# A change to a kernel

A Trainium2 kernel in raw Bass. Each change is traced through the code before it is run; then its result is given, and at the end why.

## The inputs

The reference program's inputs, by name, type and shape:

~~~text
r_bottom_output: float32 [512, 128]
ids: int32 [512, 26]
tbl_0: float32 [125000, 128]
tbl_1: float32 [1000, 128]
tbl_2: float32 [1000, 128]
tbl_3: float32 [12500, 128]
tbl_4: float32 [1000, 128]
tbl_5: float32 [1000, 128]
tbl_6: float32 [12500, 128]
tbl_7: float32 [1250, 128]
tbl_8: float32 [12500, 128]
tbl_9: float32 [12500, 128]
tbl_10: float32 [12500, 128]
tbl_11: float32 [1000, 128]
tbl_12: float32 [1250, 128]
tbl_13: float32 [1000, 128]
tbl_14: float32 [1000, 128]
tbl_15: float32 [12500, 128]
tbl_16: float32 [1000, 128]
tbl_17: float32 [12500, 128]
tbl_18: float32 [1250, 128]
tbl_19: float32 [12500, 128]
tbl_20: float32 [12500, 128]
tbl_21: float32 [1250, 128]
tbl_22: float32 [1000, 128]
tbl_23: float32 [1000, 128]
tbl_24: float32 [1000, 128]
tbl_25: float32 [1000, 128]
W_top1: float32 [479, 512]
b_top1: float32 [512]
W_top2: float32 [512, 256]
b_top2: float32 [256]
W_top3: float32 [256, 1]
~~~

## The kernel

This version passes the check below.

~~~python
import concourse.bass as bass
from concourse import mybir
from contextlib import ExitStack
BATCH, DIM, TABLES = 512, 128, 26
FEATURES = TABLES + 1
SLOTS = 32
TILE = 128
TILES = BATCH // TILE
HID1, HID2 = 512, 256
TURN = 4
COLS = FEATURES - 1
STRIPS = 4
CHUNKS = -(-COLS // STRIPS)
SPG = 4
FIRSTS = (SPG - 1) * SLOTS + COLS
BGROUPS = 8
BATCHES = TILE // SPG // BGROUPS
PICKED = [1, 2, 4, 5, 11, 13, 14]
PICKS = len(PICKED)
GATHERED = [f for f in range(TABLES) if f not in PICKED]
ORDER = PICKED + GATHERED
PICK_ROWS = 1000
RPP = -(-PICK_ROWS // 128)
WARM_UP = 10
HALF = RPP // 2
ACT_RPP = 2
FIRST_G = 1 + PICKS
TURNS = [list(range(i, min(i + TURN, FEATURES - 2))) for i in range(FIRST_G, FEATURES - 2, TURN)]
TURNS.append([FEATURES - 2, FEATURES - 1])
NT = len(TURNS)
EVEN, ODD = (NT + 1) // 2, NT // 2
LAST_ROWS = 96
PLACES = list(range(HALF, RPP)) + list(range(ACT_RPP, HALF)) + list(range(ACT_RPP))
OPENING_PE, OPENING_DVE, OPENING_ACT = [], [], []
for _i in range(PICKS):
    OPENING_PE.append(("pick", _i))
    OPENING_DVE.append(("pick", _i))
    OPENING_ACT.append(("high", _i))
    if _i == 0:
        OPENING_PE.append(("bottom", 0))
    if _i == 1:
        OPENING_DVE.append(("bottom", 0))
    if 1 <= _i < PICKS:
        OPENING_ACT.append(("out", _i - 1))
    _last = PICKS - 2
    for _g in range(NT):
        if min(_g + 1, _last) == _i:
            OPENING_PE.append(("turn", _g))
        if min(_g + 1, _last) == _i - 1:
            (OPENING_ACT if _g % 2 else OPENING_DVE).append(("turn", _g))
def strip_columns(j):
    return sum(1 for q in range(CHUNKS) if 1 + STRIPS * q + j <= COLS)
def dlrm_tower(nc, bottom, ids, picked_ids, picked, tables, w1, w2, b2, w3, out):
    f32, f32r, i32 = mybir.dt.float32, mybir.dt.float32r, mybir.dt.int32
    ALU, ACT = mybir.AluOpType, mybir.ActivationFunctionType
    with ExitStack() as ctx:
        def sb(name, shape, dt=f32):
            return ctx.enter_context(nc.sbuf_tensor(name, shape, dt))
        def ps(name, shape):
            return ctx.enter_context(nc.psum_tensor(name, shape, f32))
        def sem(name):
            return ctx.enter_context(nc.semaphore(name))
        ids_all = sb("ids_all", [128, TILES, TABLES], i32)
        ids_wide = sb("ids_wide", [128, PICKS, BATCH], i32)
        row_int = sb("row_int", [128, RPP], i32)
        row_of = sb("row_of", [128, RPP])
        minus_row = sb("minus_row", [128, RPP])
        distance = sb("distance", [128, ACT_RPP, BATCH])
        table_raw = [sb(f"table_raw{i}", [128, RPP, DIM]) for i in range(2)]
        table_hi = [sb(f"table_hi{i}", [128, RPP, DIM], f32r) for i in range(2)]
        table_lo = [sb(f"table_lo{i}", [128, RPP, DIM], f32r) for i in range(2)]
        onehot = [sb(f"onehot{i}", [128, RPP, BATCH], f32r) for i in range(2)]
        static_t = sb("static_t", [128, FIRST_G, BATCH])
        bottom_rows = sb("bottom_rows", [128, TILES, DIM])
        rows = sb("rows", [128, FEATURES - FIRST_G, DIM])
        features = sb("features", [128, TILE, SLOTS])
        pairs = sb("pairs", [128, CHUNKS, TILE])
        ident = sb("ident", [128, 128])
        w1_sb = sb("w1_sb", [128, CHUNKS + 1, HID1])
        w2_sb = sb("w2_sb", [128, HID1 // 128, HID2])
        b2_sb = sb("b2_sb", [128, HID2 // 128])
        w3_sb = sb("w3_sb", [128, HID2 // 128])
        h1 = sb("h1", [128, HID1 // 128, TILE])
        h2 = sb("h2", [128, HID2 // 128, TILE])
        y_sb = sb("y_sb", [1, BATCH])
        turn_ps = [ps(f"turn_ps{i}", [128, TURN, TILE]) for i in range(2)]
        prod_ps = [ps(f"prod_ps{i}", [128, BGROUPS, 128]) for i in range(2)]
        mlp_ps = [ps(f"mlp_ps{i}", [128, 4, TILE]) for i in range(2)]
        pick_ps = mlp_ps
        ids_in = sem("ids_in")
        wide_in = [sem(f"wide_in{i}") for i in range(PICKS)]
        first_half_in = sem("first_half_in")
        first_hi_ready = sem("first_hi_ready")
        first_lo_ready = sem("first_lo_ready")
        table_in = [sem(f"table_in{i}") for i in range(2)]
        bottom_in = sem("bottom_in")
        w1_in = sem("w1_in")
        mlp_in = sem("mlp_in")
        rows_in = [sem(f"rows_in{g}") for g in range(NT)]
        ident_zero = sem("ident_zero")
        ident_ready = sem("ident_ready")
        row_int_ready = sem("row_int_ready")
        row_of_ready = sem("row_of_ready")
        minus_row_ready = sem("minus_row_ready")
        distance_ready = sem("distance_ready")
        onehot_act = sem("onehot_act")
        hi_ready = sem("hi_ready")
        lo_ready = sem("lo_ready")
        onehot_ready = sem("onehot_ready")
        picked_done = sem("picked_done")
        picks_ready = sem("picks_ready")
        pairs_zero = sem("pairs_zero")
        pads_ready = sem("pads_ready")
        last_pick_put = sem("last_pick_put")
        warm_ready = sem("warm_ready")
        bottom_turned = sem("bottom_turned")
        bottom_ready = sem("bottom_ready")
        turned = sem("turned")
        feat_dve = sem("feat_dve")
        feat_act = sem("feat_act")
        static_put = sem("static_put")
        prods_done = sem("prods_done")
        pairs_dve = sem("pairs_dve")
        pairs_act = sem("pairs_act")
        h1_done = sem("h1_done")
        h1_ready = sem("h1_ready")
        h2_done = sem("h2_done")
        h2_ready = sem("h2_ready")
        y_done = sem("y_done")
        y_ready = sem("y_ready")
        out_done = sem("out_done")
        block = ctx.enter_context(nc.Block())
        @block.sync
        def _(sp):
            sp.dma_start(ids_all[:], ids).then_inc(ids_in, 16)
            sp.dma_start(table_raw[0][:, HALF:, :], picked[0][:, HALF:, :]).then_inc(first_half_in, 16)
            sp.dma_start(table_raw[0][:, 0:HALF, :], picked[0][:, 0:HALF, :]).then_inc(table_in[0], 16)
            for i in range(1, PICKS):
                sp.dma_start(ids_wide[:, i, :], picked_ids[i].partition_broadcast(128)).then_inc(wide_in[i], 16)
                if i >= 2:
                    sp.wait_ge(lo_ready, i - 1)
                    sp.wait_ge(hi_ready, i - 1)
                sp.dma_start(table_raw[i % 2][:], picked[i]).then_inc(table_in[i % 2], 16)
                if i == 1:
                    sp.dma_start(bottom_rows[:], bottom.rearrange("(t p) d -> p t d", p=TILE)).then_inc(bottom_in, 16)
            for c in range(CHUNKS + 1):
                sp.dma_start(w1_sb[:, c, :], w1[128 * c:128 * c + 128, :]).then_inc(w1_in, 16)
            sp.dma_start(w2_sb[:], w2.rearrange("(c p) n -> p c n", p=128)).then_inc(mlp_in, 16)
            sp.dma_start(b2_sb[:], b2).then_inc(mlp_in, 16)
            sp.dma_start(w3_sb[:], w3).then_inc(mlp_in, 16)
            sp.wait_ge(y_ready, 1 + TILES)
            sp.dma_start(out.rearrange("b n -> n b"), y_sb[:]).then_inc(out_done, 16)
            sp.wait_ge(out_done, 16)
        @block.gpsimd
        def _(pool):
            nc.gpsimd.iota(row_int[:], pattern=[[1, RPP]], base=0, channel_multiplier=RPP).then_inc(row_int_ready, 1)
            nc.gpsimd.memset(ident[:], 0.0).then_inc(ident_zero, 1)
            pool.wait_ge(ident_zero, 1)
            nc.gpsimd.affine_select(out=ident[:], in_=ident[:], compare_op=ALU.not_equal, fill=1.0, base=0,
                                    pattern=[[-1, 128]], channel_multiplier=1).then_inc(ident_ready, 1)
            nc.gpsimd.memset(features[:, :, FEATURES:SLOTS], 0.0).then_inc(pads_ready, 1)
            nc.gpsimd.memset(pairs[:], 0.0).then_inc(pairs_zero, 1)
            pool.wait_ge(pairs_zero, 1)
            nc.gpsimd.memset(pairs[64:96, CHUNKS - 1, :], 1.0).then_inc(pads_ready, 1)
            pool.wait_ge(ids_in, 16)
            for t in range(TILES):
                for g, turn in enumerate(TURNS):
                    if t >= 1:
                        pool.wait_ge(turned, NT * (t - 1) + g + 1)
                    for slot in turn:
                        table = ORDER[slot - 1]
                        nc.gpsimd.indirect_dma_start(
                            out=rows[:, slot - FIRST_G, :], out_offset=None, in_=tables[table],
                            in_offset=bass.IndirectOffsetOnAxis(ap=ids_all[:, t, table:table + 1], axis=0),
                        ).then_inc(rows_in[g], 16)
        def copy_features(engine_copy, g):
            turn = TURNS[g]
            dst = features[:, :, turn[0]:turn[-1] + 1].rearrange("p b f -> p f b")
            return engine_copy(dst, turn_ps[g % 2][:, 0:len(turn), :])
        def copy_pairs(engine_copy, k, strips):
            view = pairs[:].rearrange("p q (k m s) -> p k s m q", k=BATCHES, s=SPG)
            for s in strips:
                for j in range(STRIPS):
                    n = strip_columns(j)
                    c = s * COLS + j
                    height = min(32, FIRSTS - 32 * s)
                    src = prod_ps[k % 2][32 * s:32 * s + height, :, c:c + STRIPS * (n - 1) + 1:STRIPS]
                    last = engine_copy(view[32 * j:32 * j + height, k, s, :, 0:n], src)
            return last
        @block.vector
        def _(dve):
            def low_half(i, begin, end):
                return nc.vector.tensor_tensor(table_lo[i % 2][:, begin:end, :], table_raw[i % 2][:, begin:end, :],
                                               table_hi[i % 2][:, begin:end, :].bitcast(f32), ALU.subtract)
            def pick_operands(i):
                dve.wait_ge(wide_in[i], 16)
                if i >= 2:
                    dve.wait_ge(picked_done, i - 1)
                for c in PLACES[:-ACT_RPP]:
                    nc.vector.tensor_scalar(onehot[i % 2][:, c, :], ids_wide[:, i, :], row_of[:, c:c + 1],
                                            None, ALU.is_equal).then_inc(onehot_ready, 1)
                if i == 0:
                    dve.wait_ge(first_half_in, 16)
                    dve.wait_ge(first_hi_ready, 1)
                    low_half(0, HALF, RPP).then_inc(first_lo_ready, 1)
                dve.wait_ge(table_in[i % 2], 16 * (i // 2 + 1))
                dve.wait_ge(hi_ready, i + 1)
                low_half(i, 0, HALF if i == 0 else RPP).then_inc(lo_ready, 1)
            def features_out(t, g):
                dve.wait_ge(turned, NT * t + g + 1)
                copy_features(nc.vector.tensor_copy, g).then_inc(feat_dve, 1)
            def static_features(t, first_slot, end_slot):
                return nc.vector.tensor_copy(features[:, :, first_slot:end_slot].rearrange("p b f -> p f b"),
                                             static_t[:, first_slot:end_slot, bass.ts(t, TILE)])
            def pairs_out(t):
                for k in range(BATCHES):
                    dve.wait_ge(prods_done, BATCHES * t + k + 1)
                    copy_pairs(nc.vector.tensor_copy, k, (0, 1)).then_inc(pairs_dve, 1)
            nc.vector.memset(h1[:, 0, :], 0.0).then_inc(warm_ready, 1)
            nc.vector.memset(y_sb[0:1, 0:1], 0.0).then_inc(y_ready, 1)
            dve.wait_ge(row_int_ready, 1)
            nc.vector.tensor_copy(row_of[:], row_int[:]).then_inc(row_of_ready, 1)
            dve.wait_ge(row_of_ready, 1)
            for kind, n in OPENING_DVE:
                if kind == "pick":
                    pick_operands(n)
                elif kind == "turn":
                    features_out(0, n)
                else:
                    dve.wait_ge(bottom_turned, 1)
                    nc.vector.tensor_copy(static_t[:, 0, :], turn_ps[1][:].rearrange("p t b -> p (t b)")
                                          ).then_inc(bottom_ready, 1)
            dve.wait_ge(pads_ready, 2)
            dve.wait_ge(bottom_ready, 1)
            dve.wait_ge(picks_ready, PICKS - 1)
            static_features(0, 0, PICKS).then_inc(static_put, 1)
            pairs_out(0)
            dve.wait_ge(picks_ready, PICKS)
            with dve.Fori(1, TILES) as t:
                static_features(t, 0, FIRST_G).then_inc(static_put, 1)
                for g in range(0, NT, 2):
                    features_out(t, g)
                pairs_out(t)
        @block.scalar
        def _(act):
            def table_high(i):
                act.wait_ge(wide_in[i], 16)
                if i >= 1:
                    act.wait_ge(onehot_act, ACT_RPP * i)
                for c in range(ACT_RPP):
                    nc.scalar.activation(distance[:, c, :], ids_wide[:, i, :], ACT.Abs, bias=minus_row[:, c:c + 1]
                                         ).then_inc(distance_ready, 1)
                    if i == 0 and c == 0:
                        act.wait_ge(first_half_in, 16)
                        nc.scalar.copy(table_hi[0][:, HALF:, :], table_raw[0][:, HALF:, :]
                                       ).then_inc(first_hi_ready, 1)
                act.wait_ge(table_in[i % 2], 16 * (i // 2 + 1))
                if i >= 2:
                    act.wait_ge(picked_done, i - 1)
                end = HALF if i == 0 else RPP
                nc.scalar.copy(table_hi[i % 2][:, 0:end, :], table_raw[i % 2][:, 0:end, :]).then_inc(hi_ready, 1)
                for c in range(ACT_RPP):
                    act.wait_ge(distance_ready, ACT_RPP * i + c + 1)
                    nc.scalar.activation(onehot[i % 2][:, c, :], distance[:, c, :], ACT.Relu, bias=1.0, scale=-4.0
                                         ).then_inc(onehot_act, 1)
            def pick_out(i):
                act.wait_ge(picked_done, i + 1)
                nc.scalar.copy(static_t[:, 1 + i, :], pick_ps[i % 2][:].rearrange("p a b -> p (a b)")
                               ).then_inc(picks_ready, 1)
            def features_out(t, g):
                act.wait_ge(turned, NT * t + g + 1)
                copy_features(nc.scalar.copy, g).then_inc(feat_act, 1)
            def pairs_out(t, first):
                for k in range(BATCHES):
                    act.wait_ge(prods_done, BATCHES * t + k + 1)
                    copy_pairs(nc.scalar.copy, k, (2, 3)).then_inc(pairs_act, 1)
                    if k == 0 and not first:
                        y_out(t - 1)
            def h1_out(t, bank):
                act.wait_ge(h1_done, 2 * t + bank + 1)
                nc.scalar.activation(h1[:, 2 * bank:2 * bank + 2, :], mlp_ps[bank][:, 0:2, :], ACT.Relu
                                     ).then_inc(h1_ready, 1)
            def h2_out(t, bank):
                act.wait_ge(h2_done, 2 * t + bank + 1)
                nc.scalar.activation(h2[:, bank, :], mlp_ps[bank][:, 2, :], ACT.Relu, bias=b2_sb[:, bank:bank + 1]
                                     ).then_inc(h2_ready, 1)
            def y_out(t):
                act.wait_ge(y_done, t + 1)
                nc.scalar.copy(y_sb[0:1, bass.ts(t, TILE)], mlp_ps[0][0:1, 3, :]).then_inc(y_ready, 1)
            act.dma_start(ids_wide[:, 0, :], picked_ids[0].partition_broadcast(128)).then_inc(wide_in[0], 16)
            act.wait_ge(row_int_ready, 1)
            nc.scalar.activation(minus_row[:], row_int[:], ACT.Copy, scale=-1.0).then_inc(minus_row_ready, 1)
            act.wait_ge(minus_row_ready, 1)
            for kind, n in OPENING_ACT:
                if kind == "high":
                    table_high(n)
                elif kind == "out":
                    pick_out(n)
                else:
                    features_out(0, n)
            act.wait_ge(pads_ready, 2)
            act.wait_ge(picked_done, PICKS)
            nc.scalar.copy(features[:, :, PICKS], pick_ps[(PICKS - 1) % 2][:, 0, :]).then_inc(last_pick_put, 1)
            pick_out(PICKS - 1)
            pairs_out(0, True)
            act.wait_ge(mlp_in, 48)
            act.wait_ge(y_ready, 1)
            def tile_over_mlp(t):
                features_out(t, 1)
                h1_out(t - 1, 0)
                h1_out(t - 1, 1)
                features_out(t, 3)
                h2_out(t - 1, 0)
                for g in range(5, NT, 2):
                    features_out(t, g)
                h2_out(t - 1, 1)
                pairs_out(t, False)
            with act.Fori(1, TILES) as t:
                tile_over_mlp(t)
            t = TILES - 1
            h1_out(t, 0)
            h1_out(t, 1)
            h2_out(t, 0)
            h2_out(t, 1)
            y_out(t)
        @block.tensor
        def _(pe):
            def pick(i):
                if i == 0:
                    pe.wait_ge(first_hi_ready, 1)
                else:
                    pe.wait_ge(hi_ready, i + 1)
                if i >= 2:
                    pe.wait_ge(picks_ready, i - 1)
                acc = pick_ps[i % 2][:].rearrange("p a b -> p (a b)")
                for n, c in enumerate(PLACES):
                    if i == 0 and n == HALF:
                        pe.wait_ge(hi_ready, 1)
                    if c < ACT_RPP:
                        pe.wait_ge(onehot_act, ACT_RPP * i + c + 1)
                    else:
                        pe.wait_ge(onehot_ready, (RPP - ACT_RPP) * i + n + 1)
                    nc.tensor.matmul(acc, table_hi[i % 2][:, c, :], onehot[i % 2][:, c, :],
                                     start=(n == 0), stop=False)
                if i == 0:
                    pe.wait_ge(first_lo_ready, 1)
                else:
                    pe.wait_ge(lo_ready, i + 1)
                for n, c in enumerate(PLACES):
                    if i == 0 and n == HALF:
                        pe.wait_ge(lo_ready, 1)
                    last = nc.tensor.matmul(acc, table_lo[i % 2][:, c, :], onehot[i % 2][:, c, :],
                                            start=False, stop=(n == RPP - 1))
                last.then_inc(picked_done, 1)
            def turn(t, g):
                pe.wait_ge(rows_in[g], 16 * len(TURNS[g]) * (t + 1))
                if g >= 2:
                    if g % 2 == 0:
                        pe.wait_ge(feat_dve, EVEN * t + g // 2)
                    else:
                        pe.wait_ge(feat_act, ODD * t + g // 2)
                for i, slot in enumerate(TURNS[g]):
                    last = nc.tensor.transpose(turn_ps[g % 2][:, i, :], rows[:, slot - FIRST_G, :], ident[:])
                last.then_inc(turned, 1)
            def products(t, first):
                pe.wait_ge(static_put, t + 1)
                pe.wait_ge(feat_dve, EVEN * (t + 1))
                pe.wait_ge(feat_act, ODD * (t + 1))
                for k in range(BATCHES):
                    if not (first and k < 2):
                        pe.wait_ge(pairs_dve, BATCHES * t + k - 1)
                        pe.wait_ge(pairs_act, BATCHES * t + k - 1)
                    for m in range(BGROUPS):
                        b = (k * BGROUPS + m) * SPG
                        last = nc.tensor.matmul(
                            prod_ps[k % 2][0:FIRSTS, m, 0:SPG * COLS],
                            features[:, b:b + SPG, :].rearrange("p b f -> p (b f)")[:, 0:FIRSTS],
                            features[:, b:b + SPG, 1:FEATURES], start=True, stop=True)
                    last.then_inc(prods_done, 1)
                    if k == 0 and not first:
                        layer3(t - 1)
            def layer1_units(t, n, c, start, stop):
                k = LAST_ROWS if c == CHUNKS - 1 else 128
                rhs = static_t[:, 0, bass.ts(t, TILE)] if c == CHUNKS else pairs[0:k, c, :]
                return nc.tensor.matmul(mlp_ps[n // 2][:, n % 2, :], w1_sb[0:k, c, 128 * n:128 * n + 128], rhs,
                                        start=start, stop=stop, skip_group_check=True)
            def layer1(t, free):
                for n in (2, 3, 0, 1):
                    if n == 0:
                        pe.wait_ge(y_ready, free)
                    layer1_units(t, n, CHUNKS, n % 2 == 0, False)
                pe.wait_ge(pairs_dve, BATCHES * (t + 1))
                pe.wait_ge(pairs_act, BATCHES * (t + 1))
                for n in range(4):
                    for c in range(CHUNKS):
                        last = layer1_units(t, n, c, False, c == CHUNKS - 1)
                    if n % 2 == 1:
                        last.then_inc(h1_done, 1)
            def layer2(t, m):
                for c in range(4):
                    if m == 0 and c % 2 == 0:
                        pe.wait_ge(h1_ready, 2 * t + c // 2 + 1)
                    last = nc.tensor.matmul(mlp_ps[m][:, 2, :], w2_sb[:, c, 128 * m:128 * m + 128], h1[:, c, :],
                                            start=(c == 0), stop=(c == 3))
                last.then_inc(h2_done, 1)
            def layer3(t):
                for m in range(2):
                    pe.wait_ge(h2_ready, 2 * t + m + 1)
                    last = nc.tensor.matmul(mlp_ps[0][0:1, 3, :], w3_sb[:, m:m + 1], h2[:, m, :],
                                            start=(m == 0), stop=(m == 1))
                last.then_inc(y_done, 1)
            pe.wait_ge(warm_ready, 1)
            for _ in range(WARM_UP):
                nc.tensor.matmul(prod_ps[0][:, 0, :], h1[:, 0, :], h1[:, 0, :], start=True, stop=True)
            for kind, n in OPENING_PE:
                if kind == "pick":
                    pick(n)
                elif kind == "bottom":
                    pe.wait_ge(ident_ready, 1)
                    pe.wait_ge(bottom_in, 16)
                    for t in range(TILES):
                        last = nc.tensor.transpose(turn_ps[1][:, t, :], bottom_rows[:, t, :], ident[:])
                    last.then_inc(bottom_turned, 1)
                else:
                    if n == 1:
                        pe.wait_ge(bottom_ready, 1)
                    turn(0, n)
            pe.wait_ge(pads_ready, 2)
            pe.wait_ge(last_pick_put, 1)
            products(0, True)
            pe.wait_ge(w1_in, 16 * (CHUNKS + 1))
            pe.wait_ge(mlp_in, 48)
            def tile_over_mlp(t):
                turn(t, 0)
                turn(t, 1)
                layer1(t - 1, t)
                turn(t, 2)
                turn(t, 3)
                layer2(t - 1, 0)
                for g in range(4, NT):
                    turn(t, g)
                layer2(t - 1, 1)
                products(t, False)
            with pe.Fori(1, TILES) as t:
                tile_over_mlp(t)
            layer1(TILES - 1, TILES)
            layer2(TILES - 1, 0)
            layer2(TILES - 1, 1)
            layer3(TILES - 1)
_GATHERED = [f"tbl_{f}" for f in GATHERED]
def kernel(**inputs):
    import numpy as _np
    import concourse.bacc as _bacc
    from concourse import mybir as _mybir
    from concourse.bass_utils import run_bass_kernel_spmd as _run
    arrays = {n: _np.ascontiguousarray(inputs[n]) for n in ["r_bottom_output", "W_top2"] + _GATHERED}
    for n in ("b_top2", "W_top3"):
        arrays[n] = _np.ascontiguousarray(_np.asarray(inputs[n]).reshape(HID2 // 128, 128).T)
    ids = _np.asarray(inputs["ids"])
    arrays["picked_ids"] = _np.ascontiguousarray(ids[:, PICKED].T)
    picked = _np.zeros((PICKS, 128 * RPP, DIM), _np.float32)
    for i, f in enumerate(PICKED):
        picked[i, :PICK_ROWS] = _np.asarray(inputs[f"tbl_{f}"])
    arrays["picked"] = picked.reshape(PICKS, 128, RPP, DIM)
    arrays["ids"] = _np.ascontiguousarray(ids.reshape(TILES, TILE, TABLES).transpose(1, 0, 2))
    w = _np.asarray(inputs["W_top1"])
    w1 = _np.zeros(((CHUNKS + 1) * 128, HID1), w.dtype)
    pair_row = _np.zeros((FEATURES, FEATURES), _np.int64)
    first, second = _np.triu_indices(FEATURES, k=1)
    pair_row[first, second] = pair_row[second, first] = _np.arange(len(first))
    feature = _np.array([0] + [1 + f for f in ORDER])
    w1[128 * ((second - 1) // STRIPS) + 32 * ((second - 1) % STRIPS) + first] = \
        w[pair_row[feature[first], feature[second]]]
    w1[128 * (CHUNKS - 1) + 64] = _np.asarray(inputs["b_top1"])
    w1[128 * CHUNKS:] = w[len(first):]
    arrays["W_top1"] = w1
    nc = _bacc.Bacc("TRN2", target_bir_lowering=False, num_devices=1)
    ap = {n: nc.dram_tensor(f"in_{n}_dram", a.shape, _mybir.dt.from_np(a.dtype), kind="ExternalInput").ap()
          for n, a in arrays.items()}
    out = nc.dram_tensor("out_0_dram", (BATCH, 1), _mybir.dt.float32, kind="ExternalOutput").ap()
    dlrm_tower(nc, ap["r_bottom_output"], ap["ids"], ap["picked_ids"], ap["picked"],
               {f: ap[f"tbl_{f}"] for f in GATHERED}, ap["W_top1"], ap["W_top2"],
               ap["b_top2"], ap["W_top3"], out)
    r = _run(nc, [{f"in_{n}_dram": a for n, a in arrays.items()}], core_ids=[0])
    return r.results[0]["out_0_dram"]
~~~

## The check

Each version is built for the chip and then run in the instruction-level simulator with its race detector on. The run must end, and the outputs must be finite and agree with the reference within bounds. A version can fail by a data race, a semaphore race, a deadlock, NaN or inf, wrong values, a read of memory that it has not written, or a refusal by the build. The simulator fills memory that was never written with NaN and refuses most reads of bytes that still belong to an earlier tile.

## Change 1, to the kernel above

~~~diff
--- before.py
+++ after.py
@@ -11,9 +11,9 @@
 COLS = FEATURES - 1
 STRIPS = 4
 CHUNKS = -(-COLS // STRIPS)
+FIRSTS = FEATURES - 1
 SPG = 4
-FIRSTS = (SPG - 1) * SLOTS + COLS
-BGROUPS = 8
+BGROUPS = 16
 BATCHES = TILE // SPG // BGROUPS
 PICKED = [1, 2, 4, 5, 11, 13, 14]
 PICKS = len(PICKED)
@@ -29,7 +29,6 @@
 TURNS.append([FEATURES - 2, FEATURES - 1])
 NT = len(TURNS)
 EVEN, ODD = (NT + 1) // 2, NT // 2
-LAST_ROWS = 96
 PLACES = list(range(HALF, RPP)) + list(range(ACT_RPP, HALF)) + list(range(ACT_RPP))
 OPENING_PE, OPENING_DVE, OPENING_ACT = [], [], []
 for _i in range(PICKS):
@@ -49,7 +48,7 @@
         if min(_g + 1, _last) == _i - 1:
             (OPENING_ACT if _g % 2 else OPENING_DVE).append(("turn", _g))
 def strip_columns(j):
-    return sum(1 for q in range(CHUNKS) if 1 + STRIPS * q + j <= COLS)
+    return min(CHUNKS, COLS - CHUNKS * j)
 def dlrm_tower(nc, bottom, ids, picked_ids, picked, tables, w1, w2, b2, w3, out):
     f32, f32r, i32 = mybir.dt.float32, mybir.dt.float32r, mybir.dt.int32
     ALU, ACT = mybir.AluOpType, mybir.ActivationFunctionType
@@ -84,7 +83,7 @@
         h2 = sb("h2", [128, HID2 // 128, TILE])
         y_sb = sb("y_sb", [1, BATCH])
         turn_ps = [ps(f"turn_ps{i}", [128, TURN, TILE]) for i in range(2)]
-        prod_ps = [ps(f"prod_ps{i}", [128, BGROUPS, 128]) for i in range(2)]
+        prod_ps = [ps(f"prod_ps{i}", [128, BGROUPS, SLOTS]) for i in range(2)]
         mlp_ps = [ps(f"mlp_ps{i}", [128, 4, TILE]) for i in range(2)]
         pick_ps = mlp_ps
         ids_in = sem("ids_in")
@@ -158,10 +157,9 @@
             pool.wait_ge(ident_zero, 1)
             nc.gpsimd.affine_select(out=ident[:], in_=ident[:], compare_op=ALU.not_equal, fill=1.0, base=0,
                                     pattern=[[-1, 128]], channel_multiplier=1).then_inc(ident_ready, 1)
-            nc.gpsimd.memset(features[:, :, FEATURES:SLOTS], 0.0).then_inc(pads_ready, 1)
             nc.gpsimd.memset(pairs[:], 0.0).then_inc(pairs_zero, 1)
             pool.wait_ge(pairs_zero, 1)
-            nc.gpsimd.memset(pairs[64:96, CHUNKS - 1, :], 1.0).then_inc(pads_ready, 1)
+            nc.gpsimd.memset(pairs[96:128, CHUNKS - 1, :], 1.0).then_inc(pads_ready, 1)
             pool.wait_ge(ids_in, 16)
             for t in range(TILES):
                 for g, turn in enumerate(TURNS):
@@ -178,14 +176,12 @@
             dst = features[:, :, turn[0]:turn[-1] + 1].rearrange("p b f -> p f b")
             return engine_copy(dst, turn_ps[g % 2][:, 0:len(turn), :])
         def copy_pairs(engine_copy, k, strips):
-            view = pairs[:].rearrange("p q (k m s) -> p k s m q", k=BATCHES, s=SPG)
+            view = pairs[:].rearrange("p q (k s m) -> p k s m q", k=BATCHES, s=SPG)
             for s in strips:
                 for j in range(STRIPS):
                     n = strip_columns(j)
-                    c = s * COLS + j
-                    height = min(32, FIRSTS - 32 * s)
-                    src = prod_ps[k % 2][32 * s:32 * s + height, :, c:c + STRIPS * (n - 1) + 1:STRIPS]
-                    last = engine_copy(view[32 * j:32 * j + height, k, s, :, 0:n], src)
+                    src = prod_ps[k % 2][32 * s:32 * s + FIRSTS, :, CHUNKS * j:CHUNKS * j + n]
+                    last = engine_copy(view[32 * j:32 * j + FIRSTS, k, s, :, 0:n], src)
             return last
         @block.vector
         def _(dve):
@@ -230,7 +226,7 @@
                     dve.wait_ge(bottom_turned, 1)
                     nc.vector.tensor_copy(static_t[:, 0, :], turn_ps[1][:].rearrange("p t b -> p (t b)")
                                           ).then_inc(bottom_ready, 1)
-            dve.wait_ge(pads_ready, 2)
+            dve.wait_ge(pads_ready, 1)
             dve.wait_ge(bottom_ready, 1)
             dve.wait_ge(picks_ready, PICKS - 1)
             static_features(0, 0, PICKS).then_inc(static_put, 1)
@@ -298,7 +294,7 @@
                     pick_out(n)
                 else:
                     features_out(0, n)
-            act.wait_ge(pads_ready, 2)
+            act.wait_ge(pads_ready, 1)
             act.wait_ge(picked_done, PICKS)
             nc.scalar.copy(features[:, :, PICKS], pick_ps[(PICKS - 1) % 2][:, 0, :]).then_inc(last_pick_put, 1)
             pick_out(PICKS - 1)
@@ -371,18 +367,17 @@
                         pe.wait_ge(pairs_dve, BATCHES * t + k - 1)
                         pe.wait_ge(pairs_act, BATCHES * t + k - 1)
                     for m in range(BGROUPS):
-                        b = (k * BGROUPS + m) * SPG
-                        last = nc.tensor.matmul(
-                            prod_ps[k % 2][0:FIRSTS, m, 0:SPG * COLS],
-                            features[:, b:b + SPG, :].rearrange("p b f -> p (b f)")[:, 0:FIRSTS],
-                            features[:, b:b + SPG, 1:FEATURES], start=True, stop=True)
+                        for s in range(SPG):
+                            b = (k * SPG + s) * BGROUPS + m
+                            last = nc.tensor.matmul(prod_ps[k % 2][32 * s:32 * s + FIRSTS, m, 0:COLS],
+                                                    features[:, b, 0:FIRSTS], features[:, b, 1:FEATURES],
+                                                    start=True, stop=True)
                     last.then_inc(prods_done, 1)
                     if k == 0 and not first:
                         layer3(t - 1)
             def layer1_units(t, n, c, start, stop):
-                k = LAST_ROWS if c == CHUNKS - 1 else 128
-                rhs = static_t[:, 0, bass.ts(t, TILE)] if c == CHUNKS else pairs[0:k, c, :]
-                return nc.tensor.matmul(mlp_ps[n // 2][:, n % 2, :], w1_sb[0:k, c, 128 * n:128 * n + 128], rhs,
+                rhs = static_t[:, 0, bass.ts(t, TILE)] if c == CHUNKS else pairs[:, c, :]
+                return nc.tensor.matmul(mlp_ps[n // 2][:, n % 2, :], w1_sb[:, c, 128 * n:128 * n + 128], rhs,
                                         start=start, stop=stop, skip_group_check=True)
             def layer1(t, free):
                 for n in (2, 3, 0, 1):
@@ -411,7 +406,7 @@
                 last.then_inc(y_done, 1)
             pe.wait_ge(warm_ready, 1)
             for _ in range(WARM_UP):
-                nc.tensor.matmul(prod_ps[0][:, 0, :], h1[:, 0, :], h1[:, 0, :], start=True, stop=True)
+                nc.tensor.matmul(prod_ps[0][:].rearrange("p m f -> p (m f)")[:, 0:TILE], h1[:, 0, :], h1[:, 0, :], start=True, stop=True)
             for kind, n in OPENING_PE:
                 if kind == "pick":
                     pick(n)
@@ -425,7 +420,7 @@
                     if n == 1:
                         pe.wait_ge(bottom_ready, 1)
                     turn(0, n)
-            pe.wait_ge(pads_ready, 2)
+            pe.wait_ge(pads_ready, 1)
             pe.wait_ge(last_pick_put, 1)
             products(0, True)
             pe.wait_ge(w1_in, 16 * (CHUNKS + 1))
@@ -469,9 +464,9 @@
     first, second = _np.triu_indices(FEATURES, k=1)
     pair_row[first, second] = pair_row[second, first] = _np.arange(len(first))
     feature = _np.array([0] + [1 + f for f in ORDER])
-    w1[128 * ((second - 1) // STRIPS) + 32 * ((second - 1) % STRIPS) + first] = \
+    w1[128 * ((second - 1) % CHUNKS) + 32 * ((second - 1) // CHUNKS) + first] = \
         w[pair_row[feature[first], feature[second]]]
-    w1[128 * (CHUNKS - 1) + 64] = _np.asarray(inputs["b_top1"])
+    w1[128 * (CHUNKS - 1) + 96] = _np.asarray(inputs["b_top1"])
     w1[128 * CHUNKS:] = w[len(first):]
     arrays["W_top1"] = w1
     nc = _bacc.Bacc("TRN2", target_bir_lowering=False, num_devices=1)
~~~

### Trace

1. The diff in order.
   - Constants: `FIRSTS` goes 104 → 26 and `BGROUPS` 8 → 16, so `BATCHES` = 128/4/16 = 2 (was 4). `LAST_ROWS` is removed.
   - `strip_columns(j)` becomes `min(7, 26 - 7j)`.
   - `prod_ps` becomes [128, 16, 32] fp32.
   - Pool: the memset of `features` slots 27..31 goes with its `pads_ready` increment. The ones memset moves to `pairs[96:128, 6, :]`.
   - `copy_pairs`: new view order, source and height.
   - `pads_ready` waits on DVE, ACT and PE go 2 → 1.
   - `products`: four matmuls per `m`, each for one sample, at partitions 32s.
   - `layer1_units`: all 128 rows for every chunk.
   - Warm-up: output goes through a flattened view.
   - Host: `w1` row placement and the bias row.

2. Constants by hand. COLS = 26, CHUNKS = 7. `strip_columns` gives 7, 7, 7, 5, total 26 columns. The old constant 104 was 3·32+26, for four samples in one stationary operand. The new operand holds one sample, so 26 is consistent.

3. PSUM. 16·32·4 bytes = 2048, so each `prod_ps` is exactly one bank. The largest output offset is m=15, column 25: 15·32+25 = 505, below 512. `turn_ps`, `prod_ps` and `mlp_ps` are two tensors each of 2 KiB, so six banks of eight are used. No matmul crosses a bank.

4. Removed pad memset: does anyone still read `features` slots 27..31? The operands are `features[:, b, 0:FIRSTS]`, slots 0..25, and `features[:, b, 1:FEATURES]`, slots 1..26. Slots 0..6 come from `static_features(0, 0, PICKS)`, slot 7 from the ACT copy that increments `last_pick_put`, and slots 8..26 from the turns. For t ≥ 1, `static_features(t, 0, FIRST_G)` writes 0..7. No unwritten slot is read.

5. `pads_ready` now has a single increment, on the ones memset. That memset follows `pool.wait_ge(pairs_zero, 1)`, so value 1 implies that both memsets of `pairs` have finished. DVE and ACT each wait for 1 before their first `pairs_out(0)`. Only one instruction can meet the wait, so no ambiguity is left. On PE the wait is equally satisfied.

6. Matmul legality. K is 128, M is 26, N is 26, and the output begins at partition 0, 32, 64 or 96. The Trainium skill's TensorE page puts the column tile at the output's start partition, with those four positions allowed. Stationary width and output height both equal 26, and moving width equals the 26 output columns.
   Could `start=True` harm another group in the bank? Per the Trainium skill's PSUM page, it clears written bits over the bank and the touched quadrant, not data. Each of the 64 matmuls starts and stops its own group, so nothing accumulates later onto cleared bits. All tiles span the full row range, so the row-tile collision does not arise; different column tiles may share a bank.

7. Completion. `last.then_inc(prods_done, 1)` sits on m=15, s=3. Is s=0..2 guaranteed finished? The TensorE page states that matmuls start and complete in program order, also across tiles. The increment covers all 64.

8. Sample mapping. The product for `b = (k*SPG + s)*BGROUPS + m` lands at quadrant s, row m. Example: k=1, s=2, m=5 gives b = 6·16+5 = 101. The view `(k s m)` places k=1, s=2, m=5 at 1·64+2·16+5 = 101. First, k=0,s=0,m=0, is 0; last, k=1,s=3,m=15, is 127. Layouts agree.

9. Copies. Source `prod_ps[k % 2][32s:32s+26, :, 7j:7j+n]` has shape [26, 16, n]; destination `view[32j:32j+26, k, s, :, 0:n]` has [26, 16, n]. For j=3, n=5, source columns are 21..25, all written. Rows 26..31 of each quadrant, never written by the new matmuls, are not read because the height is `FIRSTS`. The 32-bit writes go to SBUF, with start partitions 0, 32, 64, 96.

10. Weights. Column c = 7j+q is second = c+1. The host uses chunk (second−1)%7 = q and row 32·((second−1)//7)+first = 32j+first. Example: first=3, second=26 gives c=25, j=3, q=4, row 512+96+3; the copy puts it at partition 99, chunk 4. Unwanted pairs (first ≥ second) hit zero weight and finite data.
    Does the bias row collide? Chunk 6, strip 3 would need c=27, which does not exist, and the j=3 copy stops at q=4. The ones at `pairs[96:128, 6, :]` therefore survive every tile. `w1` row 128·6+96 carries `b_top1`; rows 97..127 there are zero. One bias is added.

11. Full-height `layer1_units`. `pairs` was zeroed everywhere, so rows 26..31 of each strip and chunk 5's strip 3 are zero. `w1_sb` loads eight chunks in full, and PE waits for 16·8. Rows 96..127 of chunk 6, formerly excluded, are written on both sides.

12. Bank reuse with BATCHES=2. At t=0 both batches skip the wait, using fresh banks 0 and 1. At t=1, k=0 waits for 2+0−1 = 1: the t=0, k=0 read of bank 0. k=1 waits for 2, the read of bank 1. At t=3 the waits are 5 and 6. Each is on both `pairs_dve` and `pairs_act`, and both counts rise once per batch.
    DVE and ACT may read one bank together, but DVE takes s=0,1 (partitions 0..57) and ACT s=2,3 (64..121). These are different quadrants, which the PSUM page permits. They write disjoint columns of `pairs`, since s selects different m blocks.

13. Order around the loop. ACT runs `pairs_out` k=0, then `y_out(t-1)`, then k=1. PE runs products k=0, `layer3(t-1)`, then k=1 with a wait on the previous tile's value 2t. No cycle: layer3 needs `h2_ready`, issued before ACT's `pairs_out`. At t=1, layer1(0) waits for 2 on both pair counts, met by t=0.
    `pairs` overwrite: DVE and ACT wait for `prods_done` 2t+1, issued after layer1(t−1) on PE, so its reads are complete. `features` overwrite: both engines have waited for prods_done 2t before tile t's copies.

14. Warm-up writes columns 0..127 of bank 0 with zero operands under `warm_ready`. The later products follow on PE in order, and no reader sees it before prods_done.

15. Weighing. No fault was found. The riskiest new access is the set of single-sample matmuls at partitions 32s into one bank, read by two engines. It is closed by `prods_done` on the last matmul, the quadrant split, and the reuse waits `BATCHES * t + k - 1`. The remaining doubt is builder acceptance of an fp32 output starting at partition 96, which the TensorE page supports. The forecast is a pass.

Verdict before the run: it passes the check (chance of passing: 88 in 100).

### Result

The version failed with a data race.

~~~text
PsumBankConflict: PSUM bank conflict (core 0): PE WRITE(mlp_ps0) and the earlier Activation READ(mlp_ps0) both use PSUM bank 4, partitions 0-31, and nothing orders them: the earlier instruction is Activation instruction #49 and engine PE is only synchronized with Activation instructions through #48.
Prior Instruction I-622 : ACT TensorCopy wait:S[picked_done]>=7 out=[dt.float32@static_t_set+3584:[[4096, 128], [1, 512]]] in=[dt.float32@mlp_ps0_set:[[512, 128], [1, 512]]]  update:S[picks_ready]++1
Current Instruction I-1125 :  PE Matmult wait:S[y_ready]>=R[PE_PE___fori_1095_i_snap_1098] out=[dt.float32@mlp_ps0_set:[[512, 128], [1, 128]]] in=[dt.float32@static_t_set:R[PE_tmp_1120][[4096, 128], [1, 128]], dt.float32@w1_sb_set+3584:[[4096, 128], [1, 128]]] start_tensor_calc=True stop_tensor_calc=False tile_size=(128, 128) tile_position=(0, 0) 
~~~

## Trying a fix

PE instruction I-1125, in `layer1` of the loop's first tile, writes `mlp_ps0` (bank 4); ACT instruction I-622, number 49, is `pick_out(6)`, still able to be reading it. PE knows ACT only through number 48, the copy before it that raises `last_pick_put`. The wait shown, `y_ready` for `free` = 1, is met by the DVE memset. Before the change, `products(0, True)` at k = 2 waited for `pairs_act` 1, raised after `pick_out(6)`. `BGROUPS = 16` makes `BATCHES` 2, so k < 2 skips every such wait; the next `pairs_act` wait follows the static-feature matmuls. PE needs a wait for `picks_ready` at `PICKS` before the loop. After `products(0, True)` it leaves those products unblocked. `mlp_ps1` is already covered: `pick_out(5)` precedes `last_pick_put`.

~~~diff
--- before.py
+++ after.py
@@ -424,4 +424,5 @@
             pe.wait_ge(last_pick_put, 1)
             products(0, True)
+            pe.wait_ge(picks_ready, PICKS)
             pe.wait_ge(w1_in, 16 * (CHUNKS + 1))
             pe.wait_ge(mlp_in, 48)
~~~

The seventh `picks_ready` increment sits on I-622 itself, so its read of bank 4 ends before `layer1` starts. ACT reaches `pick_out(6)` needing only `picked_done` 7 from PE, so no cycle forms, and no later increment of `picks_ready` exists. Later reuse of `mlp_ps0` is ordered by `h1_ready`, `h2_ready` and `y_ready`. The remaining risk is a value error or another hidden order after this point; the recounted layout and bank waits show none. Chance of passing: 93 in 100.

The patched version passed the check.

The run confirms that the added wait orders I-622's read; it was not run on a chip. It cures the fault and keeps the whole change. It gives up overlap of `pick_out(6)` with PE's `turn(1, 0)`, `turn(1, 1)` and first `mlp_ps[1]` matmuls. Beside the `last_pick_put` wait would also do. "Needing only `picked_done` 7 from PE" is false: ACT's opening also waits for `turned`, signalled before PE's new wait.

## Why change 1 failed

The rule is the PSUM page's: a TensorE write and a ScalarE read of one bank and quadrant must be ordered. Before the change, a wait meant for reuse of `prod_ps` gave that order by accident.

On a chip, the PSUM page says an overlap raises `PSUM_COLLISION` and spoils the read. PE's 128 product matmuls and its load waits come first, so overlap looks unlikely, but nothing excludes it; not run.

The trace in hindsight. Step 12 is true of `prod_ps` but stopped short: "At t=0 both batches skip the wait, using fresh banks 0 and 1." It did not ask what else the skipped waits ordered on PE, although `pick_ps = mlp_ps` is printed.

Step 13 is also true as quoted but left out the order: "At t=1, layer1(0) waits for 2 on both pair counts." In `layer1` that wait comes after the four matmuls on chunk `CHUNKS`. Reading ACT's order from the `last_pick_put` copy to `pairs_out(0, True)` against it would have shown the gap.

Step 15's "No fault was found" fell with them, and its doubt about the build was misplaced: the version reached the simulator, and the patched version passed with those outputs at partition 96.

Steps 1 and 2 give the old `FIRSTS` as 104, but 3·32+26 is 122. Step 11 calls rows 26..31 of each strip zero, but in chunk 6's strip 3 they hold ones, which meet zero weights. Neither slip bears on the race. The deciding layout and bank-size counts of steps 3, 8 and 10 hold on recount.

To carry over. When a changed trip count makes a guarded wait never run, list every earlier instruction of the signalling engine that the wait ordered, including reads of PSUM tensors under another name. Then check which wait stands before, not after, the next write to that bank.
